# A change to a kernel

A Trainium2 kernel in Tile for eight cores. Each change is traced through the code before it is run; then its result is given, and at the end why.

## The inputs

From the reference program:

~~~python
kernel_name = 'mk_sandwich_d1_jaxref_r2_320b6b'
~~~

The reference program's inputs, by name, type and shape, before any split over the cores:

~~~text
L0_attn_x: bfloat16 [8, 1024, 512]
L0_attn_Wq: bfloat16 [512, 512]
L0_attn_bq: bfloat16 [512]
L0_attn_Wk: bfloat16 [512, 512]
L0_attn_bk: bfloat16 [512]
L0_attn_Wv: bfloat16 [512, 512]
L0_attn_bv: bfloat16 [512]
L0_attn_Wo: bfloat16 [512, 512]
L0_attn_bo: bfloat16 [512]
L0_ffn_weight: bfloat16 [512, 512]
~~~

## The kernel

This version passes the check below.

~~~python
import ml_dtypes
import numpy as np
import concourse.bass as bass
import concourse.tile as tile
from concourse import mybir
from concourse.libnrt import (
    PhysicalAddress,
    get_dma_mask_from_physical,
    logical_to_physical_core_id,
)
DT = mybir.dt
A = mybir.AluOpType
AF = mybir.ActivationFunctionType
AX = mybir.AxisListType
F32, BF, FP = DT.float32, DT.bfloat16, DT.float16
D, T, NT, NH = 512, 1024, 8, 16
EPS = 1e-5
QS = float(1.0 / np.sqrt(32.0))
MAGIC = 1536.0
SAFE = 22.0
ORDER = """
ln0 ln1 wq wk wv qk00 v0 v1 v2 v3 at000 at001 qk10 ln2 at100 at101 qk20 ln3 at200 at201 qk30 at300 at301 nm00 nm10 qk01 qk11 qk21 qk31 nm01 nm11 bd gu v4 v5 v6 v7 co br te cf t0 t1 t2 t3 at010 at011 at110 at111 at210 at211 at310 at311 t4 t5 t6 t7
"""
MODEW = 2
def input_shard_spec():
    return {"L0_attn_x": (("core_a", "core_b", "hbm"), None, None)}
def _hadamard():
    h = np.array([[1.0]])
    while h.shape[0] < D // 2:
        h = np.block([[h, h], [h, -h]])
    return h
def _bf_consts():
    ident = np.eye(128)
    had = _hadamard().reshape(2, 128, 256).transpose(1, 0, 2).reshape(128, D)
    sel = np.zeros((128, 128))
    sel[0:2, :] = 1.0
    p, q = np.arange(128)[:, None], np.arange(64)[None, :]
    m = np.where(p >= 64, (p - 64 <= q), True).astype(np.float64)
    blk = (np.arange(128)[:, None] // 32 == np.arange(32)[None, :] // 8).astype(np.float64)
    one = np.ones((128, 32))
    return np.concatenate([ident, sel, blk, one] + [m] * 8 + [had], axis=1).astype(ml_dtypes.bfloat16)
def _causal_decay():
    d = np.arange(128)[:, None] + 896 - np.arange(1920)[None, :]
    return np.where(d >= 0, -d.astype(np.float64), -60000.0).astype(np.float16)
def _f_consts():
    p = np.arange(128, dtype=np.float64)
    c = np.zeros((128, 8), np.float32)
    c[:, 0] = p - 96
    c[:, 2] = EPS
    c[:, 3] = -MAGIC
    c[:, 4] = np.log(1e-5 * np.sqrt(512.0))
    c[:, 5] = MAGIC
    return c
class Sched:
    ENG = "PADG"
    def __init__(self, rings):
        self.free = {e: 0.0 for e in self.ENG}
        self.mode = ""
        self.rings = rings
        self.rel = {t: [] for t in rings}
        self.ev = {}
        self.live = []
        self.n = 0
        self.busy = {}
        self.log = []
    def add(self, gen, prio=None):
        self.n += 1
        self.live.append([gen, next(gen), self.n if prio is None else prio])
    def _cand(self, r, prio):
        rdy = r["rdy"]
        for n in r["need"]:
            if n not in self.ev:
                return None
            rdy = max(rdy, self.ev[n])
        for t in set(r["alloc"]):
            n = r["alloc"].count(t)
            held = sum(q is None for q in self.rel[t])
            done = sorted(q for q in self.rel[t] if q is not None)
            k = len(done) - (self.rings[t] - held - n)
            if k > len(done):
                return None
            if k > 0:
                rdy = max(rdy, done[k - 1])
        best = None
        for e, c in r["eng"].items():
            if e == "P" and r["mode"] != self.mode:
                c += 0.11
            st = max(rdy, self.free[e])
            if best is None or st + c < best[2]:
                best = (st, prio + MODEW * (e == "P" and r["mode"] != self.mode), st + c, e)
        return best
    def run(self, until=None):
        while self.live:
            best = None
            for it in self.live:
                c = self._cand(it[1], it[2])
                if c and (best is None or c[:2] < best[0][:2]):
                    best = (c, it)
            assert best, [(it[2], it[1]) for it in self.live]
            (st, _, end, e), it = best
            r = it[1]
            self.free[e] = end
            self.busy[e] = self.busy.get(e, 0.0) + end - st
            self.log.append((st, end, e, it[0].__name__, it[2]))
            if e == "P":
                self.mode = r["mode"]
            hs = []
            for t in r["alloc"]:
                self.rel[t].append(None)
                hs.append((t, len(self.rel[t]) - 1))
            for t, k in r["free"]:
                self.rel[t][k] = end + LAT
            for n in r["sets"]:
                self.ev[n] = end + LAT
            try:
                it[1] = it[0].send((e, end + LAT, hs))
            except StopIteration:
                self.live.remove(it)
LAT = 0.15
def R(eng, cost=None, rdy=0.0, need=(), alloc=(), free=(), mode="f", sets=()):
    return dict(
        eng=eng if isinstance(eng, dict) else {eng: cost},
        rdy=rdy, need=list(need), alloc=list(alloc), free=list(free), mode=mode, sets=list(sets),
    )
def kernel(tc: tile.TileContext, ins: dict, outs: list) -> None:
    nc = tc.nc
    v, g_, a, pe, sp = nc.vector, nc.gpsimd, nc.scalar, nc.tensor, nc.sync
    out = outs[0]
    x = ins["L0_attn_x"][0].rearrange("(t p) d -> p t d", p=128)
    cb = nc.inline_tensor(_bf_consts(), name="cbf")
    cf = nc.inline_tensor(_f_consts(), name="cf32")
    cd = nc.inline_tensor(_causal_decay(), name="cdecay")
    with (
        tc.tile_pool(name="w", bufs=1) as w,
        tc.tile_pool(name="k", bufs=3) as k,
        tc.tile_pool(name="psm", bufs=8, space=bass.MemoryType.PSUM) as psm,
    ):
        def ps(shape, dt=F32, name="m"):
            return psm.tile(shape, dt, name=name, tag="m")
        recv = [w.tile([128, 7, D], BF, name=f"recv{t}") for t in range(NT)]
        with tc.collective(
            replica_groups=[list(range(8))], shared_outs=[r[:] for r in recv], sems=NT
        ) as cc:
            a.preload_act_table_set("natural_log_exp_and_others")
            cbt = w.tile([128, 320 + 512 + D], BF, name="cbt")
            cft = w.tile([128, 8], F32, name="cft")
            xs = [w.tile([128, 2, D], BF, name=f"x{i}", tag="xr", bufs=4) for i in range(4)]
            W = {n: k.tile([128, 4, D], BF, name="W" + n, tag="Wn", bufs=4) for n in "qkvof"}
            dram = {n: ins[f] for n, f in dict(q="L0_attn_Wq", k="L0_attn_Wk", v="L0_attn_Wv", o="L0_attn_Wo", f="L0_ffn_weight").items()}
            bcol = {n: w.tile([128, 4], BF, name="b" + n) for n in "qkv"}
            bo0 = w.tile([128, D], BF, name="bo0")
            def wload(n, eng):
                eng.dma_start(out=W[n][:], in_=dram[n].rearrange("(a p) i -> p a i", p=128))
            sp.dma_start(out=xs[0][:], in_=x[:, 0:2, :])
            a.dma_start(out=cbt[:, 0:320], in_=cb[:, 0:320])
            wload("q", sp)
            sp.dma_start(out=xs[1][:], in_=x[:, 2:4, :])
            a.dma_start(out=cft[:], in_=cf[:, :])
            for n in "qkv":
                a.dma_start(out=bcol[n][:], in_=ins["L0_attn_b" + n].rearrange("(c p) -> p c", p=128))
            wload("k", sp)
            wload("v", sp)
            sp.dma_start(out=xs[2][:], in_=x[:, 4:6, :])
            sp.dma_start(out=xs[3][:], in_=x[:, 6:8, :])
            sp.dma_start(out=cbt[:, 320:], in_=cb[:, 320:])
            wload("o", sp)
            wload("f", sp)
            g_.memset(bo0[:], 0.0)
            sp.dma_start(out=bo0[0:1, :], in_=ins["L0_attn_bo"][None, :])
            S = Sched(dict(m=8, T=8, T3=6, P=3, sq=1, u=2))
            for n, t in dict(x0=3.2, Wq=4.9, x1=5.7, Wk=7.5, Wv=9.1, x2=10.0, x3=10.8, msk=11.3, Wo=12.9, Wf=14.6).items():
                S.ev[n] = t
            S.free = dict(P=2.0, A=2.0, D=2.0, G=2.0)
            identb = cbt[:, 0:128]
            sel = cbt[:, 128:256]
            blk = cbt[:, 256:288]
            one = cbt[:, 288:289]
            msk = cbt[:, 320:832]
            had = cbt[:, 832:].rearrange("p (c d) -> p c d", c=2)
            identh = w.tile([128, 128], FP, name="identh")
            v.tensor_copy(identh[:], identb)
            bD, _, cEps, cNM, cLF, cM = (cft[:, i : i + 1] for i in range(6))
            def evac(e, out, in_):
                if e == "A":
                    a.copy(out, in_)
                else:
                    v.tensor_copy(out, in_)
            def evac_bias(e, out, in_, bias, scale=1.0):
                if e == "A":
                    a.activation(out, in_, AF.Identity, bias=bias, scale=scale)
                elif scale == 1.0:
                    v.tensor_scalar(out, in_, bias, None, A.add)
                else:
                    v.tensor_scalar(out, in_, scale, bias, A.mult, A.add)
            WT = {n: w.tile([128, 4, D], BF if n in "qkvf" else FP, name="WT" + n) for n in "qkvof"}
            def wprep(n):
                for c2 in range(2):
                    _, t, (m,) = yield R("P", 0.62, need=["W" + n], alloc="m")
                    p_ = ps([128, 2, D], BF, name="wtp")
                    for j in range(2):
                        for o in range(4):
                            pe.transpose(p_[:, j, o * 128 : o * 128 + 128], W[n][:, o, (2 * c2 + j) * 128 : (2 * c2 + j) * 128 + 128], identb)
                    e, t, _ = yield R(dict(A=0.9, D=0.6), rdy=t, free=[m], sets=[f"WT{n}{c2}"])
                    evac(e, WT[n][:, 2 * c2 : 2 * c2 + 2, :], p_[:])
            negc = w.tile([128, 2], BF, name="negc")
            g_.memset(negc[:], -1.0 / D)
            def center(n, src, need):
                t = 0.0
                sm = k.tile([128, D], FP, name="sm", tag="sm", bufs=2)
                for o in range(3):
                    _, t, _ = yield R("G", 1.15, rdy=t, need=need)
                    g_.tensor_tensor(sm[:], sm[:] if o else src[:, 0, :], src[:, o + 1, :], A.add)
                _, t, (m,) = yield R("P", 0.3, rdy=t, alloc="m")
                pm = ps([128, 4, 2])
                for c in range(4):
                    pe.matmul(pm[:, c, :], sm[:, c * 128 : c * 128 + 128], negc[:], start=True, stop=True)
                mu = k.tile([128, 4, 2], F32, name="mu", bufs=2)
                _, tm, _ = yield R("D", 0.13, rdy=t, free=[m])
                v.tensor_copy(mu[:], pm[:])
                for c in range(4):
                    _, t, (m,) = yield R("P", 0.33, alloc="m")
                    p_ = ps([128, D], BF, name="wop")
                    for o in range(4):
                        pe.transpose(p_[:, o * 128 : o * 128 + 128], src[:, o, c * 128 : c * 128 + 128], identb)
                    e, t, _ = yield R(dict(A=0.48, D=0.34), rdy=max(t, tm), free=[m], sets=[f"WT{n}{c}"])
                    evac_bias(e, WT[n][:, c, :], p_[:], mu[:, c, 0:1])
            mv = w.tile([128, NT, 2], F32, name="mv1")
            lnv = w.tile([128, NT], F32, name="lnv")
            r1 = w.tile([128, NT], F32, name="r1")
            sgx = w.tile([128, NT], F32, name="sgx")
            e1 = w.tile([128, NT], F32, name="e1")
            xn = w.tile([128, NT, D], FP, name="xn")
            xT = [w.tile([128, 4, 512], FP, name=f"xT{h}", tag="xT", bufs=2) for h in range(2)]
            def ln1(i):
                sl = slice(2 * i, 2 * i + 2)
                _, t, _ = yield R("D", 1.4, need=[f"x{i}"])
                for t_ in (2 * i, 2 * i + 1):
                    st = k.tile([128, 6], F32, name="st1")
                    v.bn_stats(st[:], xs[i][:, t_ % 2, :])
                    v.bn_aggr(mv[:, t_, :], st[:])
                _, t, _ = yield R("A", 0.35, rdy=t)
                a.activation(lnv[:, sl], mv[:, sl, 1], AF.Ln, bias=cEps)
                a.activation(r1[:, sl], lnv[:, sl], AF.Exp, scale=-0.5)
                _, t, _ = yield R("D", 0.66, rdy=t)
                for t_ in (2 * i, 2 * i + 1):
                    v.tensor_scalar(xn[:, t_, :], xs[i][:, t_ % 2, :], mv[:, t_, 0:1], r1[:, t_ : t_ + 1], A.subtract, A.mult)
                _, t, (m,) = yield R("P", 0.62, rdy=t, alloc="m")
                p_ = ps([128, 2, 4, 128], FP, name="xtp")
                for j in range(2):
                    for c in range(4):
                        pe.transpose(p_[:, j, c, :], xn[:, 2 * i + j, c * 128 : c * 128 + 128], identh[:])
                e, t, _ = yield R(dict(A=0.9, D=0.6), rdy=t, free=[m], sets=[f"xT{i}"])
                dst = xT[i // 2][:, :, (i % 2) * 256 : (i % 2) * 256 + 256].rearrange("p c (j t) -> p j c t", j=2)
                evac(e, dst, p_[:])
                yield R("A", 0.19, rdy=t, sets=[f"sgx{i}"])
                a.activation(sgx[:, sl], lnv[:, sl], AF.Exp, scale=0.5)
                yield R("G", 0.32, rdy=t, sets=[f"e1{i}"])
                g_.tensor_tensor(e1[:, sl], r1[:, sl], r1[:, sl], A.mult)
                g_.tensor_scalar(e1[:, sl], e1[:, sl], EPS, None, A.mult)
            bqs = w.tile([128, 4], F32, name="bqs")
            bkf = w.tile([128, 4], F32, name="bkf")
            QA = w.tile([128, 4, 2, 512], FP, name="QA")
            QT = [[QA[:, g, h, :] for h in range(2)] for g in range(4)]
            KA = w.tile([128, 4, 2, 576], FP, name="KA")
            KT = [[KA[:, g, h, :] for h in range(2)] for g in range(4)]
            VA = w.tile([128, NT, NH, 33], FP, name="VA")
            V1 = [VA[:, t, :, :] for t in range(NT)]
            V2 = [w.tile([128, NH, 33], FP, name=f"V2{t}") for t in range(NT)]
            for t in range(NT):
                g_.memset(V1[t][:, :, 32:33], 1.0)
            g_.memset(V2[0][0:64, :, :], 0.0)
            for g in range(4):
                g_.memset(KT[g][0][:, 0:64], 0.0)
            g_.tensor_copy(bkf[:], bcol["k"][:])
            g_.tensor_scalar(bqs[:], bcol["q"][:], QS, None, A.mult)
            def qk(g, h):
                xn_ = [f"xT{2 * h}", f"xT{2 * h + 1}"]
                _, t, (m, m2) = yield R("P", 1.06, need=xn_ + ["WTq0", "WTq1"], alloc="mm")
                q_ = ps([128, 512])
                for c in range(4):
                    pe.matmul(q_[:], WT["q"][:, c, g * 128 : g * 128 + 128], xT[h][:, c, :], start=c == 0, stop=c == 3)
                tq = t
                _, t, _ = yield R("P", 1.06, need=["WTk0", "WTk1"])
                k_ = ps([128, 512])
                for c in range(4):
                    pe.matmul(k_[:], WT["k"][:, c, g * 128 : g * 128 + 128], xT[h][:, c, :], start=c == 0, stop=c == 3)
                e, _, _ = yield R(dict(A=0.48, D=0.66), rdy=tq, free=[m], sets=[f"Q{g}{h}"])
                evac_bias(e, QT[g][h][:], q_[:], bqs[:, g : g + 1], QS)
                need = [f"K{g}0"] if h else []
                e, t, _ = yield R(dict(A=0.48, D=0.66), rdy=t, need=need, free=[m2], sets=[] if h else [f"K{g}{h}"])
                evac_bias(e, KT[g][h][:, 64:], k_[:], bkf[:, g : g + 1])
                if h == 1:
                    _, t, _ = yield R("G", 0.2, rdy=t, sets=[f"K{g}{h}"])
                    g_.tensor_copy(KT[g][1][:, 0:64], KT[g][0][:, 512:576])
            def vproj(t):
                _, t_, (m,) = yield R("P", 1.06, need=[f"xT{t // 2}", "WTv0", "WTv1"], alloc="m")
                p_ = ps([128, 512])
                for c in range(4):
                    pe.matmul(p_[:], xT[t // 4][:, c, (t % 4) * 128 : (t % 4) * 128 + 128], WT["v"][:, c, :], start=c == 0, stop=c == 3)
                e, t_, _ = yield R(dict(A=0.48, D=0.66), rdy=t_, free=[m])
                evac(e, V1[t][:, :, 0:32], p_[:].rearrange("p (h d) -> p h d", h=NH))
                S.ev[f"V{t}"] = t_ + 2.6
                sp.dma_start(out=V2[t][64:128, :, :], in_=V1[t][0:64, :, :])
                if t + 1 < NT:
                    sp.dma_start(out=V2[t + 1][0:64, :, :], in_=V1[t][64:128, :, :])
            OA = w.tile([128, NT + 4, D], FP, name="OA")
            bad = {}
            On = [OA[:, 4 * h : 4 * h + 4, :] for h in range(2)]
            def att(g, h, pr, extra=()):
                _, t, (s0, s1, pb) = yield R("P", 0.42, need=[f"Q{g}{h}", f"K{g}{h}"] + ["safe"] * h, alloc=["m", "m", "P"], mode="r")
                P = k.tile([128, 2, 8, 64], BF, name="P", bufs=3)
                s = [ps([128, 8, 64], name="s") for i in range(2)]
                for qb in range(8):
                    for i in range(2):
                        r = slice(32 * (2 * pr + i), 32 * (2 * pr + i) + 32)
                        pe.matmul(s[i][:, qb, :], KT[g][h][r, qb * 64 : qb * 64 + 128], QT[g][h][r, qb * 64 : qb * 64 + 64], start=True, stop=True)
                for i in range(2):
                    _, t, _ = yield R("A", 0.48, rdy=t, free=[s1 if i else s0])
                    a.activation(P[:, i, :, :], s[i][:], AF.Exp, bias=bD)
                e, t, _ = yield R(dict(D=0.62, G=2.2), rdy=t, need=["msk"])
                Pf = P[:].rearrange("p i m q -> p i (m q)")
                (v if e == "D" else g_).tensor_tensor(Pf, Pf, msk.unsqueeze(1).broadcast_to([128, 2, 512]), A.mult)
                _, t, (m,) = yield R("P", 0.6, rdy=t, need=[f"V{4 * h + j}" for j in range(4)], alloc="m", free=[pb], mode="c")
                o = ps([128, 4, 2, 33])
                for qb in range(8):
                    for i in range(2):
                        hd = 4 * g + 2 * pr + i
                        vv = V1 if qb % 2 else V2
                        e = qb % 2
                        pe.matmul(o[64 * e : 64 * e + 64, qb // 2, i, :], P[:, i, qb, :], vv[4 * h + qb // 2][:, hd, :], start=True, stop=True)
                _, t, _ = yield R("D", 0.45, rdy=t, free=[m], sets=[f"O{g}{h}{pr}"])
                rd = k.tile([128, 4, 2], F32, name="rd")
                v.reciprocal(rd[:], o[:, :, :, 32])
                h0 = (4 * g + 2 * pr) * 32
                dst = OA[:, bass.ds(bad["r"] * 4 + 4, 4), h0 : h0 + 64] if h else OA[:, 0:4, h0 : h0 + 64]
                dst = dst.rearrange("p t (i d) -> p t i d", i=2)
                v.tensor_tensor(dst, o[:, :, :, 0:32], rd[:].unsqueeze(3).broadcast_to([128, 4, 2, 32]), A.mult)
            nm = w.tile([128, 4], F32, name="nm")
            flag = w.tile([1, 1], DT.int32, name="flag")
            def norms(i, h):
                X = KT if i else QT
                off = 64 if i else 0
                sqs, hq = [], None
                for g in range(4):
                    _, t, hs = yield R("G", 1.15, need=[f"{'QK'[i]}{g}{h}"], alloc=[] if g else ["sq"])
                    hq = hq or hs[0]
                    sq = k.tile([128, 512], BF, name="sq", tag="sq", bufs=4)
                    src = X[g][h][:, off : off + 512]
                    g_.tensor_tensor(sq[:], src, src, A.mult)
                    sqs.append(sq)
                _, t, (m,) = yield R("P", 0.4, rdy=t, alloc="m", mode="n", free=[hq])
                p_ = ps([128, 512], name="nrm")
                for g in range(4):
                    pe.matmul(p_[32 * g : 32 * g + 32, :], blk, sqs[g][:], start=True, stop=True, tile_position=(0, 32 * g))
                _, t, _ = yield R("D", 0.6, rdy=t, free=[m], sets=[f"nm{i}{h}"])
                v.tensor_reduce(nm[:, 2 * i + h : 2 * i + h + 1], p_[:], AX.X, A.max)
            def bound():
                _, t, _ = yield R("D", 0.4, need=[f"nm{i}{h}" for i in range(2) for h in range(2)])
                c = k.tile([128, 4], F32, name="bc", bufs=1)
                ok = k.tile([128, 1], BF, name="ok", bufs=1)
                v.tensor_tensor(c[:, 0:2], nm[:, 0:4:2], nm[:, 1:4:2], A.max)
                v.tensor_tensor(c[:, 2:3], c[:, 0:1], c[:, 1:2], A.mult)
                v.tensor_scalar(ok[:], c[:, 2:3], SAFE * SAFE, None, A.is_le)
                _, t, (m,) = yield R("P", 0.15, rdy=t, alloc="m")
                p_ = ps([1, 1], name="okp")
                pe.matmul(p_[:], ok[:], one, start=True, stop=True)
                _, t, _ = yield R("D", 0.15, rdy=t, free=[m], sets=["flag"])
                v.tensor_scalar(flag[:], p_[:], 127.5, None, A.is_lt)
            def full_attention():
                tbl = k.tile([128, 1920], FP, name="tbl", tag="Wn", bufs=4)
                a.dma_start(out=tbl[:], in_=cd[:, :])
                Qf = QA[:].rearrange("p g h q -> p (g h q)")
                Kf = KA[:].rearrange("p g h q -> p (g h q)")
                Vf = VA[:].rearrange("p t h d -> p t (h d)")
                Of = OA[:].rearrange("p t d -> p (t d)")
                with tc.For_i(0, 4) as g, tc.For_i(0, NT) as t:
                    Qm = k.tile([128, 4, 128], FP, name="Qm", tag="T3", bufs=6)
                    v.memset(Qm[:], 0.0)
                    for i in range(4):
                        r = slice(32 * i, 32 * i + 32)
                        v.tensor_copy(Qm[r, i, :], Qf[r, bass.ds(g * 1024 + t * 128, 128)])
                    for i in range(4):
                        sc_ = k.tile([128, 1024], F32, name="fs", tag="Wn", bufs=4)
                        for j in range(2):
                            p_ = ps([128, 512], name="fsp")
                            pe.matmul(p_[:], Qm[:, i, :], Kf[:, bass.ds(g * 1152 + (576 * j + 64), 512)], start=True, stop=True)
                            v.tensor_tensor(sc_[:, 512 * j : 512 * j + 512], p_[:], tbl[:, bass.ds(t * -128 + (896 + 512 * j), 512)], A.add)
                        mx = k.tile([128, 4], F32, name="mx")
                        v.tensor_reduce(mx[:, 0:1], sc_[:], AX.X, A.max)
                        v.tensor_scalar(mx[:, 1:2], mx[:, 0:1], -1.0, None, A.mult)
                        P = k.tile([128, 1024], BF, name="fP", tag="P", bufs=3)
                        a.activation(P[:], sc_[:], AF.Exp, bias=mx[:, 1:2])
                        p_ = ps([128, 8, 128], BF, name="fpt")
                        for kt in range(8):
                            pe.transpose(p_[:, kt, :], P[:, kt * 128 : kt * 128 + 128], identb)
                        PT = k.tile([128, 8, 128], BF, name="fPT", tag="P", bufs=3)
                        a.copy(PT[:], p_[:])
                        o = ps([128, 33], name="fo")
                        for kt in range(8):
                            pe.matmul(o[:], PT[:, kt, :], Vf[:, kt, bass.ds(g * 132 + 33 * i, 33)], start=kt == 0, stop=kt == 7)
                        v.reciprocal(mx[:, 2:3], o[:, 32:33])
                        v.tensor_scalar(Of[:, bass.ds(t * 512 + g * 128 + 32 * i, 32)], o[:, 0:32], mx[:, 2:3], None, A.mult)
            def guard():
                need = [f"O{g}0{pr}" for g in range(4) for pr in range(2)]
                yield R("P", 0.2, need=need + ["flag"], sets=["safe"])
                for e in "PAD":
                    S.free[e] = max(S.free[e], S.ev["flag"]) + 1.8
                S.ev["safe"] = S.free["P"]
                E = mybir.EngineType
                bad["r"] = nc.values_load(flag[0:1, 0:1], engines=(E.PE, E.Activation, E.DVE, E.SP, E.Pool), min_val=0, max_val=1)
                with tc.If(bad["r"] > 0, preferred_fallthrough_block=False):
                    full_attention()
            brow = w.tile([128, D], FP, name="brow")
            def bias_row():
                _, t, hu = yield R("D", 0.4, need=["WTo3"], alloc="uu")
                bvb = k.tile([128, 4, 128], BF, name="bvb", tag="u", bufs=2)
                v.tensor_copy(bvb[:], bcol["v"][:].unsqueeze(2).broadcast_to([128, 4, 128]))
                _, t, (m,) = yield R("P", 1.32, rdy=t, need=[f"WTo{c}" for c in range(4)], alloc="m")
                p_ = ps([128, D])
                for c in range(4):
                    pe.matmul(p_[:], bvb[:, c, :], WT["o"][:, c, :], start=c == 0, stop=False)
                pe.matmul(p_[:], sel, bo0[:], start=False, stop=True)
                st = k.tile([128, 6], F32, name="stb")
                m_ = k.tile([128, 2], F32, name="mvb")
                _, t, _ = yield R("D", 2.3, rdy=t, free=[m] + hu, sets=["brow"])
                v.bn_stats(st[:], p_[:])
                v.bn_aggr(m_[:], st[:])
                full = w.tile([128, D], F32, name="bfull")
                hi = k.tile([128, D], FP, name="bhi", tag="u", bufs=2)
                v.tensor_scalar(full[:], p_[:], m_[:, 0:1], None, A.subtract)
                v.tensor_copy(hi[:], full[:])
                v.tensor_tensor(brow[:], full[:], hi[:], A.subtract)
                v.tensor_copy(brow[0:1, :], hi[0:1, :])
            tt = k.tile([128, 4, D], BF, name="tt", tag="Wn", bufs=4)
            def tern():
                sc = w.tile([128, 4], F32, name="sc")
                th = w.tile([128, 4], F32, name="th")
                nth = w.tile([128, 4], F32, name="nth")
                t = 0.0
                for o in range(4):
                    _, t, _ = yield R("D", 0.6, rdy=t, need=["Wf"])
                    v.tensor_reduce(sc[:, o : o + 1], W["f"][:, o, :], AX.X, A.add, apply_absolute_value=True)
                _, t, _ = yield R("D", 0.25, rdy=t)
                v.tensor_scalar(sc[:], sc[:], 1.0 / D, 1e-5, A.mult, A.max)
                v.tensor_scalar(th[:], sc[:], 0.5, None, A.mult)
                v.tensor_scalar(nth[:], sc[:], -0.5, None, A.mult)
                for o in range(4):
                    _, t, hu = yield R("D", 0.65, rdy=t, alloc="u")
                    u = k.tile([128, D], BF, name="u", tag="u", bufs=2)
                    v.tensor_scalar(u[:], W["f"][:, o, :], nth[:, o : o + 1], sc[:, o : o + 1], A.is_lt, A.mult)
                    v.tensor_scalar(tt[:, o, :], W["f"][:, o, :], th[:, o : o + 1], sc[:, o : o + 1], A.is_gt, A.mult)
                    _, t, _ = yield R("G", 1.15, rdy=t, sets=[f"tt{o}"], free=hu)
                    g_.tensor_tensor(tt[:, o, :], tt[:, o, :], u[:], A.subtract)
            resp = {}
            def res(t):
                if t // 2 not in resp:
                    resp[t // 2] = w.tile([128, 2, D], BF, name=f"res{t // 2}", tag="xr", bufs=4)
                return resp[t // 2][:, t % 2, :]
            def tail(ts):
                n = len(ts)
                t0 = ts[0]
                h = t0 // 4
                Rn = range(n)
                sl = slice(t0, t0 + n)
                ct = 0.31 * n
                ce = dict(A=0.07 + 0.42 * n, D=0.07 + 0.27 * n)
                def trans(src, name):
                    p_ = ps([128, n, 4, 128], FP, name=name + "p")
                    for i in Rn:
                        for c in range(4):
                            pe.transpose(p_[:, i, c, :], src(i)[:, c * 128 : c * 128 + 128], identh[:])
                    return p_, k.tile([128, n, 4, 128], FP, name=name, tag="T3", bufs=6)
                need = ["safe"] + [f"O{g}{h}{pr}" for g in range(4) for pr in range(2)]
                _, t, (m, T, q3) = yield R("P", ct, need=need, alloc=["m", "T", "T3"])
                p_, OT = trans(lambda i: On[h][:, ts[i] % 4, :], "OT")
                e, t, _ = yield R(ce, rdy=t, free=[m])
                evac(e, OT[:], p_[:])
                ss = k.tile([128, 16, n], F32, name="ss", bufs=8)
                ys, ms, ta = [], [], []
                tq = t
                for i in Rn:
                    _, t, hs = yield R("P", 1.32, rdy=tq, need=["brow"] + [f"WTo{c}" for c in range(4)], alloc=[] if i else "m" * n, free=[q3] if i == n - 1 else [])
                    ms += hs
                    y = ps([128, D], name="y")
                    pe.matmul(y[:], sel, brow[:], start=True, stop=False)
                    for c in range(4):
                        pe.matmul(y[:], OT[:, i, c, :], WT["o"][:, c, :], start=False, stop=c == 3)
                    ys.append(y)
                    _, t, _ = yield R("A", 0.58, rdy=t)
                    junk = k.tile([128, D], BF, name="junk", tag="junk", bufs=2)
                    a.activation(junk[:], y[:], AF.Square, accum_out=ss[:, 0, i : i + 1])
                _, t, _ = yield R("A", 0.35, rdy=t)
                a.activation(ss[:, 1, :], ss[:, 0, :], AF.Ln, bias=cEps, scale=1.0 / D)
                a.activation(ss[:, 2, :], ss[:, 1, :], AF.Exp, scale=-0.5)
                if ("xm", h) not in resp:
                    resp["xm", h] = w.tile([128, 4, D], FP, name=f"xm{h}", tag="xT", bufs=2)
                xm = resp["xm", h][:, t0 % 4 : t0 % 4 + n, :]
                for i in Rn:
                    _, t, _ = yield R("D", 0.68 if i else 0.8, rdy=t, free=[ms[i]])
                    if i == 0:
                        v.tensor_tensor(ss[:, 2, :], ss[:, 2, :], r1[:, sl], A.mult)
                    v.scalar_tensor_tensor(xm[:, i, :], ys[i][:], ss[:, 2, i : i + 1], xn[:, ts[i], :], A.mult, A.add)
                tx = t
                bf = k.tile([128, n, 2, D // 2], FP, name="bf", tag="bq", bufs=8)
                _, t, _ = yield R("D", 0.14 + 0.28 * n, rdy=t)
                xh_ = xm.rearrange("p n (c d) -> p n c d", c=2)
                v.tensor_tensor(bf[:, :, 0, :], xh_[:, :, 0, :], xh_[:, :, 1, :], A.add)
                v.tensor_tensor(bf[:, :, 1, :], xh_[:, :, 0, :], xh_[:, :, 1, :], A.subtract)
                _, t, (m, q3) = yield R("P", ct, rdy=t, alloc=["m", "T3"])
                p_, xmT = trans(lambda i: bf[:, i, :, :].rearrange("p c d -> p (c d)"), "xmT")
                e, tT, _ = yield R(ce, rdy=t, free=[m])
                evac(e, xmT[:], p_[:])
                for i in Rn:
                    _, t, _ = yield R("A", 0.62, rdy=tx)
                    junk2 = k.tile([128, D], BF, name="junk2", tag="junk", bufs=2)
                    a.activation(junk2[:], xm[:, i, :], AF.Square, accum_out=ss[:, 3, i : i + 1])
                _, t, _ = yield R("D", 0.12, rdy=t, need=[f"e1{j // 2}" for j in ts])
                v.scalar_tensor_tensor(ss[:, 4, :], ss[:, 3, :], 1.0 / D, e1[:, sl], A.mult, A.add)
                _, tl, _ = yield R("A", 0.35, rdy=t)
                a.activation(ss[:, 5, :], ss[:, 4, :], AF.Ln)
                a.activation(ss[:, 6, :], ss[:, 5, :], AF.Exp, bias=cLF, scale=0.5)
                _, t, sb = yield R("P", 0.56 * n, rdy=tT, alloc="m" * n, need=["msk"], free=[q3])
                xh2 = [ps([128, D], name="xh") for i in Rn]
                for i in Rn:
                    for c in range(4):
                        pe.matmul(xh2[i][:, (c // 2) * 256 : (c // 2) * 256 + 256], xmT[:, i, c, :], had[:, c % 2, :], start=c % 2 == 0, stop=c % 2 == 1)
                _, t, _ = yield R("D", 0.08 + 0.55 * n, rdy=t)
                for i in Rn:
                    v.tensor_reduce(ss[:, 7, i : i + 1], xh2[i][:], AX.X, A.max, apply_absolute_value=True)
                _, t, _ = yield R("D", 0.3, rdy=max(t - LAT, tl))
                v.tensor_tensor(ss[:, 8, :], ss[:, 7, :], ss[:, 6, :], A.max)
                v.tensor_scalar(ss[:, 8, :], ss[:, 8, :], 1.0 / 7.0, None, A.mult)
                v.reciprocal(ss[:, 9, :], ss[:, 8, :])
                qm = k.tile([128, n, D], FP, name="qm", tag="bq", bufs=8)
                for i in Rn:
                    e, t, _ = yield R(dict(D=0.66, A=0.62), rdy=t, free=[sb[i]])
                    if e == "D":
                        v.tensor_scalar(qm[:, i, :], xh2[i][:], ss[:, 9, i : i + 1], MAGIC, A.mult, A.add)
                    else:
                        a.activation(qm[:, i, :], xh2[i][:], AF.Identity, bias=cM, scale=ss[:, 9, i : i + 1])
                _, t, (m, q3) = yield R("P", ct, rdy=t, alloc=["m", "T3"])
                p_, qT = trans(lambda i: qm[:, i, :], "qT")
                _, t, _ = yield R("D", 0.07 + 0.27 * n, rdy=t, free=[m])
                v.tensor_scalar(qT[:], p_[:], -MAGIC, 7.0, A.add, A.min)
                tT = t
                yield R("D", 0.26)
                v.tensor_tensor(ss[:, 10, :], ss[:, 9, :], ss[:, 9, :], A.mult)
                v.tensor_tensor(ss[:, 11, :], ss[:, 10, :], ss[:, 4, :], A.mult)
                if ("x1", h) not in resp:
                    resp["x1", h] = k.tile([128, 4, D], FP, name=f"x1{h}", tag="Wn", bufs=4)
                x1 = resp["x1", h][:, t0 % 4 : t0 % 4 + n, :]
                f2, sb = [], []
                for i in Rn:
                    _, t, hs = yield R("P", 1.06, rdy=tT, need=[f"WTf{c}" for c in range(4)], alloc="m", free=[q3] if i == n - 1 else [])
                    sb += hs
                    f2.append(ps([128, D], name="f"))
                    for c in range(4):
                        pe.matmul(f2[i][:], qT[:, i, c, :], WT["f"][:, c, :], start=c == 0, stop=c == 3)
                    yield R("A", 0.54)
                    a.activation(x1[:, i, :], xm[:, i, :], AF.Identity, bias=mv[:, ts[i], 0:1], scale=sgx[:, ts[i] : ts[i] + 1])
                    _, t, _ = yield R("A", 0.58, rdy=t)
                    junk3 = k.tile([128, D], BF, name="junk3", tag="junk", bufs=2)
                    a.activation(junk3[:], f2[i][:], AF.Square, accum_out=ss[:, 12, i : i + 1])
                _, t, _ = yield R("D", 0.12, rdy=t)
                v.scalar_tensor_tensor(ss[:, 13, :], ss[:, 11, :], EPS * D * D, ss[:, 12, :], A.mult, A.add)
                _, t, _ = yield R("A", 0.35, rdy=t)
                a.activation(ss[:, 14, :], ss[:, 13, :], AF.Ln, scale=1.0 / D)
                a.activation(ss[:, 15, :], ss[:, 14, :], AF.Exp, scale=-0.5)
                for i in Rn:
                    _, t, _ = yield R("D", 0.68, rdy=t, free=[sb[i]] + ([T] if i == n - 1 else []))
                    v.scalar_tensor_tensor(res(ts[i]), f2[i][:], ss[:, 15, i : i + 1], x1[:, i, :], A.mult, A.add)
            gens = {}
            for i in range(4):
                gens[f"ln{i}"] = ln1(i)
            for n in "qkv":
                gens["w" + n] = wprep(n)
            for h in range(2):
                for g in range(4):
                    gens[f"qk{g}{h}"] = qk(g, h)
                    for pr in range(2):
                        gens[f"at{g}{h}{pr}"] = att(g, h, pr)
                for i in range(2):
                    gens[f"nm{i}{h}"] = norms(i, h)
            for t in range(NT):
                gens[f"v{t}"] = vproj(t)
                gens[f"t{t}"] = tail([t])
            gens["co"] = center("o", W["o"], ["Wo"])
            gens["br"] = bias_row()
            gens["te"] = tern()
            gens["cf"] = center("f", tt, [f"tt{o}" for o in range(4)])
            gens["bd"] = bound()
            gens["gu"] = guard()
            for i, n in enumerate(ORDER.split()):
                S.add(gens.pop(n), prio=i)
            assert not gens
            with tc.manual_schedule(engines={mybir.EngineType.PE, mybir.EngineType.Activation, mybir.EngineType.DVE, mybir.EngineType.Pool}):
                S.run()
            EST = max(S.free.values())
            def routes(arm):
                lg = arm.logical
                base = lg - lg % 8
                phys = [logical_to_physical_core_id(base + r, arm.node_id_4) for r in range(8)]
                return lg % 8, phys
            for arm in tc.SwitchCoreId([mybir.EngineType.Pool, mybir.EngineType.SP], n=256):
                rank, phys = routes(arm)
                if rank:
                    root = PhysicalAddress.from_phys(phys[0], node_id=arm.node_id_4)
                    mask = get_dma_mask_from_physical(phys[rank], phys[0])
                    for t in range(NT):
                        cc.remote_dma(
                            recv[t][:, rank - 1, :],
                            res(t),
                            remote_sem=cc.sems[t],
                            pid=root.pnc,
                            routing_id=root.rid,
                            dma_engine_mask=mask,
                        )
                else:
                    cc.wait_entry_barrier(synchronizes=[r[:] for r in recv])
                    inc = sum(get_dma_mask_from_physical(phys[r], phys[0]).bit_count() for r in range(1, 8))
                    for t in range(NT):
                        sp.dma_start(out=out[0, t * 128 : t * 128 + 128, :], in_=res(t))
                        cc.wait_inc(cc.sems[t], inc, acquire=[recv[t][:]])
                        sp.dma_start(
                            out=out[1:8, t * 128 : t * 128 + 128, :].rearrange("r p d -> p r d"),
                            in_=recv[t][:],
                        )
~~~

## The check

Each version is built for the chip and then run in the instruction-level simulator with its race detector on. The run must end, and the outputs must be finite and agree with the reference within bounds. A version can fail by a data race, a semaphore race, a deadlock, NaN or inf, wrong values, a read of memory that it has not written, or a refusal by the build. The simulator fills memory that was never written with NaN and refuses most reads of bytes that still belong to an earlier tile. Tile gives a tile its slot at its first write; tiles of one tag take their slots in the order in which the code first writes them, while other ready work may be reordered; a deadlock over slots is found when the kernel is built.

## Change 1, to the kernel above

~~~diff
--- before.py
+++ after.py
@@ -19,9 +19,11 @@
 MAGIC = 1536.0
 SAFE = 22.0
 ORDER = """
-ln0 ln1 wq wk wv qk00 v0 v1 v2 v3 at000 at001 qk10 ln2 at100 at101 qk20 ln3 at200 at201 qk30 at300 at301 nm00 nm10 qk01 qk11 qk21 qk31 nm01 nm11 bd gu v4 v5 v6 v7 co br te cf t0 t1 t2 t3 at010 at011 at110 at111 at210 at211 at310 at311 t4 t5 t6 t7
+qk01 qk00 v0 nm00 at000 at110 v3 at010 at310 t5 qk11 nm10 v5 qk30 qk10 nm01 br t0 qk31 qk20 at200
+ln0 wk at300 at311 v1 ln3 at001 at101 at211 wv at201 qk21 t7 gu at210 at111 ln1 v7 at100 ln2 at301
+te wq nm11 v2 t6 t4 t3 t2 cf at011 bd v6 v4 t1 co
 """
-MODEW = 2
+MODEW = 12
 def input_shard_spec():
     return {"L0_attn_x": (("core_a", "core_b", "hbm"), None, None)}
 def _hadamard():
~~~

### Trace

1. Hunk by hunk. `ORDER` is rewritten: same kind of names, new sequence, so `prio` changes for every generator. It touches the emission order on PE, ACT, DVE and Pool, hence the first writes in tags m, Wn, xT, xr, u, P, T3, sq, bq. `MODEW` goes from 2 to 12: a tie-break term only. No shape, semaphore or index changes.

2. Is the new list a permutation? Lines hold 21, 21 and 15 names, 57 in all. The generators are 4 ln, 3 w, 8 qk, 8 v, 16 at, 4 nm, 8 t and co, br, te, cf, bd, gu: 57. All sixteen `at` names occur once. `gens.pop(n)` and `assert not gens` hold.

3. What does prio control? `c[:2] < best[0][:2]` compares start time first, then prio. A generator is never emitted before its `need` events: `if n not in self.ev: return None`. So t5 at place 9 still waits for `safe` and `O..1..`; br waits for `WTo3`. MODEW enters only the second element and cannot let work past a need.

4. Can the ring model lock on m (8)? qk takes `alloc="mm"` and its second PE step needs `WTk0`, `WTk1` before q_ is evacuated. Four qk started before wk would hold 8 banks and starve wprep. Events: Wk is at 7.5; qk*0 needs xT0 and xT1, and x1 arrives at 5.7 followed by 1.4 + 0.35 + 0.66 + 0.62 + 0.6 plus latencies, about 10. PE is free at 7.5, so wk starts by time, despite its later prio. Closed.

5. qk01 now outranks qk00, and `need = [f"K{g}0"] if h else []` holds m2. At most four h=1 generators can hold one m2 each, since q_ is freed without that need. Four banks remain and a qk*0 needs two. It proceeds.

6. Tag xT (2 slots): xT0, xT1, then xm. t5 may write xm1 first. A tail needs `safe`; guard needs every `O{g}0{pr}` and `flag`, so V0..3, and all Q and K. xT0 thus has no reader left; xT1 may still be read by v4, v6. An h=0 tail uses xT0's slot; an h=1 tail needs O..1.., so V4..7, and both slots are then free. Tag xr: all ln1 precede any tail, so xs slots are free for res.

7. Tag Wn (4 slots) is not in the ring model. Wq..Wo fill it, and Wf takes the first freed slot on SP. wq is ready at 4.9 while PE is idle, so late prio 43 does not delay it much. guard emits `tbl` and at least one `fs`, needing two slots. Live candidates there: Wo until co ends, Wf until te ends, tt from te until cf ends. Three live would leave one slot and a build deadlock. co is now last and te precedes it, so is that reached? te is ready at 14.6; DVE has about 17 of ln and attention work plus shared evacuations before guard, so it finds gaps. On Pool, te outranks nm11, the sixteen products take 18.4, and flag waits for all. te therefore most likely ends before guard, leaving Wo and tt: two slots free. A small chance remains, as the full schedule is not computed here.

8. PSUM inside guard: full_attention needs one free m bank. Before flag, the pending holders are v4, v6, co, cf, each with one bank and evacuators that are not blocked. Eight held at once is implausible.

9. full_attention reads Vf for all eight tiles, while guard does not need V4..7, and v6, v4 now rank near the end. If guard came first, a taken branch would read unwritten V. The branch runs only where `SAFE * SAFE` is exceeded; the inputs are not printed, though a normalised x makes this unlikely. PE also has slack while Pool finishes the last norms. Att h=1 itself lists V4..7, and V2[4]'s lower half comes from v3, ordered through `safe`.

10. Other tags: sq is ring 1 with four bufs, u is ring 2 with `alloc="uu"`; sm and mu have two users and two slots; bq has eight slots, and a tail holds bf or qm, never both. T3 and P hold nothing at guard, as tails and h=1 attention need `safe`. Bank conflicts between two engines are ordered by Tile whatever the emission order, and the skill page on PSUM requires that guarding per bank × quadrant; no tile layout changed.

11. Weighing: but for V4..7 in a taken branch (step 9), data dependencies are carried by `need` and by Tile, so reordering alters time and the choice of engine, not what is computed. The riskiest place is guard's `tbl` and `fs` in Wn, closed if te's subtractions, ranked above nm11, are out before flag. A build deadlock there is the main alternative. The forecast is a pass.

Verdict before the run: it passes the check (chance of passing: 66 in 100).

### Result

The version deadlocked.

~~~text
concourse.bass_interp.DeadlockException: Deadlock detected!
Tile fsp_1057 (needed by I-1023, BassTileConditionalBlock from kernel.py::413) is waiting for a slot of tag 'm' of pool 'psm' (bufs=8); only 1 of that tag's slots is held (by wop_1004), but this control-flow block can't start until as many are free as its body uses.
If the tiles on a line above must be live at the same time, raise bufs= for their tag or give some of them another tag.
Core 0, ins I-1192, InstActivation from kernel.py::192 deadlocked waiting for instruction I-1023, BassTileConditionalBlock from kernel.py::413 to start in instruction I-1192
Core 0, ins I-1196, InstMatmult from kernel.py::318 deadlocked waiting for instruction I-1023, BassTileConditionalBlock from kernel.py::413 to start in instruction I-1196
Core 0, ins I-1196, InstMatmult from kernel.py::318 deadlocked waiting for instruction I-1182, InstMatmult from kernel.py::402 to start in instruction I-1196
Core 0, ins I-1197, InstMatmult from kernel.py::318 deadlocked waiting for instruction I-1196, InstMatmult from kernel.py::318 to start in instruction I-1197
Core 0, ins I-1198, InstMatmult from kernel.py::318 deadlocked waiting for instruction I-1182, InstMatmult from kernel.py::402 to start in instruction I-1198
Core 0, ins I-1198, InstMatmult from kernel.py::318 deadlocked waiting for instruction I-1196, InstMatmult from kernel.py::318 to start in instruction I-1198
Core 0, ins I-1199, InstMatmult from kernel.py::318 deadlocked waiting for instruction I-1198, Inst
~~~

## Trying a fix

The message, cut at its end, says the conditional block I-1023 cannot start: of 8 slots of tag 'm', wop_1004 holds one. One held slot is enough, so the body needs all eight; it creates 16 such tiles per pass. I-1192 is the activation of `evac_bias` that frees wop_1004, and it waits for the block. So `center` wrote `wop`, then `guard` was emitted, then the evacuation. The new `ORDER`, with co last and cf late, lets guard fall between them; guard's need omits both. The repair must have every bank holder emitted completely first: `WTf0` to `WTf3` for cf, `brow` for br and through it co, and `V0` to `V7` for vproj. This also releases Wo, Wf and tt in Wn, and writes all of V that `full_attention` reads. The `need` list covers all these together.

~~~diff
--- before.py
+++ after.py
@@ -405,5 +405,6 @@
             def guard():
                 need = [f"O{g}0{pr}" for g in range(4) for pr in range(2)]
-                yield R("P", 0.2, need=need + ["flag"], sets=["safe"])
+                need += ["flag", "brow"] + [f"WTf{c}" for c in range(4)] + [f"V{t}" for t in range(NT)]
+                yield R("P", 0.2, need=need, sets=["safe"])
                 for e in "PAD":
                     S.free[e] = max(S.free[e], S.ev["flag"]) + 1.8
~~~

After these events only second-half attention and tails remain with PSUM work, and both wait for `safe`, so no m slot spans the block. Wn, P and T3 have no pending users either. None of co, cf, te, br or vproj needs `safe`, so the longer list closes no cycle. The new risk is the changed emission after guard exposing another slot order; tails and attention holding m never wait for another ring, which makes that small. Chance of passing: 88 in 100.

The patched version passed the check.

The run confirms that the longer `need` ends the deadlock; the patched version was not run on a chip. It cures the fault: every step that holds an `m` bank outside the block is emitted whole before it, or waits for `safe`. It gives up overlap, since untouched co, cf or vproj work can no longer follow guard. `brow`, `WTf` and `V` were not tested alone. Another place to mend is `full_attention`, whose `m` tiles could be made once outside its loops, so that the body names fewer of them.

## Why change 1 failed

A conditional block starts only when all slots that its body uses are free or already held by tiles that it uses. Under `tc.manual_schedule` the engines keep emission order, so a release emitted behind the block waits for it. `_cand` tests banks only for tags in `alloc`, and the step of `guard` has none. The passing kernel has the same body and step; no line protected them, only an emission order that left no needed slot open there.

On a chip. The build stops while the instructions are being ordered, so no program exists and nothing reaches a chip.

The trace in hindsight. Step 8 went wrong: "full_attention needs one free m bank". The loop body's `ps` calls were not counted against `bufs=8`, though they and the missing `alloc` in `guard` were printed. "Evacuators that are not blocked" is false too: an evacuation emitted after `guard` stands behind the block on its engine. The step's list of holders also leaves out `br`, whose `bias_row` takes an `m` bank and waits for the `WTo` events, not for `safe`. Step 7 had already placed `co` last, so an open `wop` at `guard` was the case to follow.

Step 7 makes the same miscount for `Wn`: `tbl` and four `fs` are five tiles in four slots, not a need for two. That te ends early was assumed. The message does not report this tag, so a `Wn` fault is not shown by the run; the patched version has co, te and cf finished before `guard`, which leaves no earlier user of `Wn`.

Step 9's doubt about V4 to V7 was sound as a hazard of a taken branch, though no run showed it. The patched version adds all eight `V{t}` to `guard`'s `need`.

To carry over. When a reordering moves work around a Tile conditional block, count every tile its body names per tag, up to `bufs`. Then check that at least that many slots of each tag are free at that point or already held by those tiles, counting as taken every other slot whose release is emitted after the block on an engine that `tc.manual_schedule` keeps in emission order.
